# A change to a kernel

A Trainium2 kernel in raw Bass. Each change is traced through the code before it is run; then its result is given, and at the end why.

## The inputs

The reference program's inputs, by name, type and shape:

~~~text
x: float32 [8, 128, 128]
ctx_768: float32 [8, 128, 96]
mask_BxS_bf1: bool [8, 128]
mask_BxS2_bf1: bool [8, 128]
mask_BxS2_bk0: bool [8, 128]
L0_attn_Wq: float32 [128, 1024]
L0_attn_Wk: float32 [128, 1024]
L0_attn_Wv: float32 [128, 1024]
L0_attn_Wo: float32 [1024, 128]
L0_xattn_Wq: float32 [128, 512]
L0_xattn_Wk: float32 [96, 512]
L0_xattn_Wv: float32 [96, 512]
L0_xattn_Wout: float32 [512, 128]
L0_xattn_bout: float32 [128]
L0_ffn_router_w: float32 [8, 128]
L0_ffn_w1: float32 [8, 128, 512]
L0_ffn_b1: float32 [8, 512]
L0_ffn_w2: float32 [8, 512, 128]
L0_ffn_b2: float32 [8, 128]
L1_attn_Wq: float32 [16, 128, 64]
L1_attn_Wk: float32 [16, 128, 64]
L1_attn_Wv: float32 [16, 128, 64]
L1_attn_proj_w: float32 [128, 1024]
L1_attn_proj_b: float32 [128]
L1_xattn_Wq: float32 [128, 128]
L1_xattn_Wk: float32 [96, 128]
L1_xattn_Wv: float32 [96, 128]
L1_xattn_W_film_in: float32 [128, 256]
L1_xattn_b_film_in: float32 [256]
L1_xattn_W_film_out: float32 [128, 256]
L1_xattn_b_film_out: float32 [256]
L1_xattn_g_norm_in: float32 [128]
L1_xattn_b_norm_in: float32 [128]
L1_xattn_g_norm_out: float32 [128]
L1_xattn_b_norm_out: float32 [128]
L1_xattn_g_ffn: float32 [128]
L1_xattn_b_ffn: float32 [128]
L1_xattn_W1: float32 [128, 512]
L1_xattn_b1: float32 [512]
L1_xattn_W2: float32 [512, 128]
L1_xattn_b2: float32 [128]
L1_xattn_log_dt: float32 [128]
L1_xattn_A_re: float32 [128, 64]
L1_xattn_A_im: float32 [128, 64]
L1_xattn_C_re: float32 [128, 64]
L1_xattn_C_im: float32 [128, 64]
L1_xattn_D_skip: float32 [128]
L1_xattn_mod_gate: float32 []
L1_ffn_wqkv: float32 [2, 128, 1536]
L1_ffn_q_scale: float32 [2, 64]
L1_ffn_k_scale: float32 [2, 64]
L1_ffn_wo: float32 [2, 512, 128]
L1_ffn_ln_g: float32 [2, 128]
L1_ffn_ln_b: float32 [2, 128]
L1_ffn_w1: float32 [2, 128, 682]
L1_ffn_b1: float32 [2, 682]
L1_ffn_w2: float32 [2, 341, 128]
L1_ffn_b2: float32 [2, 128]
L2_attn_Wq: float32 [128, 128]
L2_attn_bq: float32 [128]
L2_attn_Wk: float32 [128, 128]
L2_attn_bk: float32 [128]
L2_attn_Wv: float32 [128, 128]
L2_attn_bv: float32 [128]
L2_attn_Wo: float32 [128, 128]
L2_attn_bo: float32 [128]
L2_attn_rel_k_emb: float32 [257, 8]
L2_attn_rel_v_emb: float32 [257, 8]
L2_xattn_Wq: float32 [128, 128]
L2_xattn_Wk: float32 [96, 128]
L2_xattn_Wv: float32 [96, 128]
L2_xattn_Wo: float32 [128, 128]
L2_ffn_gate_w: float32 [128, 8]
L2_ffn_w1: float32 [8, 128, 512]
L2_ffn_w2: float32 [8, 512, 128]
L3_attn_Wq_down: float32 [128, 1024]
L3_attn_Wk_down: float32 [128, 1024]
L3_attn_Wv_down: float32 [128, 1024]
L3_attn_Wq_up_c: float32 [64, 4]
L3_attn_Wq_up_e: float32 [64, 4]
L3_attn_Wk_up_c: float32 [64, 4]
L3_attn_Wk_up_e: float32 [64, 4]
L3_attn_Wv_up: float32 [64, 8]
L3_attn_Wc: float32 [128, 128]
L3_xattn_ln_x_g: float32 [96]
L3_xattn_ln_x_b: float32 [96]
L3_xattn_ln_l_g: float32 [128]
L3_xattn_ln_l_b: float32 [128]
L3_xattn_qn_g: float32 [64]
L3_xattn_kn_g: float32 [64]
L3_xattn_Wq: float32 [128, 128]
L3_xattn_Wkv: float32 [256, 96]
L3_xattn_Wlkv: float32 [256, 128]
L3_xattn_Wo: float32 [128, 128]
L3_xattn_bo: float32 [128]
L3_ffn_w_g: float32 [128, 8]
L3_ffn_c_fc: float32 [8, 128, 512]
L3_ffn_c_proj: float32 [8, 512, 128]
~~~

## The kernel

This version passes the check below. Parts that the changes do not touch are left out, as marked.

~~~python
import itertools
from contextlib import ExitStack
import numpy as np
import concourse.bass as bass
from concourse import mybir
LAYERS = (0, 1, 2, 3, 4, 5, 6, 7, 8, 9, 10, 11)
ALU = mybir.AluOpType
ACT = mybir.ActivationFunctionType
F32 = mybir.dt.float32
BF16 = mybir.dt.bfloat16
AX_X = mybir.AxisListType.X
ds = bass.ds
P = 128
B = 8
PAIRS = B // 2
D = 128
CTX = 96
# ... lines 18 to 21 left out
    def __init__(self, sem, names, base=0):
        self.sem, self.names, self.now, self.base = sem, list(names), 0, base
# ... lines 24 to 42 left out
    def at(self, name, it=0):
        place = self.names.index(name)
        if isinstance(it, int) and it == self.last_turn:
            place -= sum(n in self.left_out for n in self.names[:place])
        return (it + 1) * len(self.names) + (self.base + place + 1)
# ... lines 48 to 93 left out
        self.tensor, self.at = tensor, 0
# ... lines 95 to 106 left out
def layer_l0_xattn(core, tag, w):
    nc, ps, norm = core.nc, core.ps, NormInBlock(core, ready=2)
# ... lines 109 to 113 left out
    wq, wk, wv = w.take(H * K), w.take(H * K), w.take(H * K)
# ... lines 115 to 122 left out
    half = lambda h: slice(h * BANK, h * BANK + BANK)
    (ones_set, x_out, biased, filled, emptied, scores, tops, shifted, turned, exped, valued, inverse, normed, added) = (
        core.count(n) for n in (
            "ones_set", "x_out", "x_biased", "bank_filled", "bank_emptied", "attn_scores", "attn_tops", "attn_shifted",
# ... lines 127 to 138 left out
    with nc.Block(tag, no_gpsimd_drain=True) as block:
        @block.gpsimd
        def _(pool):
            nc.gpsimd.memset(vaug[:, :, :, K:K + 1], 1.0).then_inc(ones_set.sem, ones_set.up())
# ... lines 143 to 153 left out
        def _(pe):
# ... lines 155 to 162 left out
            def project(kind, n, m=0):
                out = bank()
                if kind == "k":
                    t = nc.tensor.matmul(out[:, :], wk[0:CTX, m * P:(m + 1) * P], core.ctxT[0:CTX, half(n)],
                                         start=True, stop=True)
                elif kind == "v":
                    t = nc.tensor.matmul(out[:, :], core.ctxT[0:CTX, n * P:(n + 1) * P], wv[0:CTX, :],
                                         start=True, stop=True)
                else:
                    for i in range(2):
                        t = nc.tensor.matmul(out[:, i * 2 * P:(i + 1) * 2 * P], wq[:, (2 * m + i) * P:(2 * m + i + 1) * P],
# ... lines 174 to 182 left out
            for n in TURNS:
# ... lines 184 to 212 left out
                if 0 <= n < B:
                    pe.wait_ge(emptied.sem, emptied.at(emptied_at["v", n]))
                    if n == 0:
                        pe.wait_ge(ones_set.sem, ones_set.at(0))
# ... lines 217 to 308 left out
        self.sem, self.raised, self.base = sem, 0, 0
    def up(self, by=1):
        self.raised += by
        return by
    def at(self, n, by=1):
        return self.base + (n + 1) * by
class NormInBlock:
    EVENTS = ("stats", "aggr", "eps", "rstd", "xn", "turned")
    def __init__(self, core, src=None, out=None, earlier=None, ready=0, begun=0):
        self.begun, self.skipped = begun, begun + (earlier.skipped if earlier is not None else 0)
        self.core, self.nc, self.ready = core, core.nc, ready
        self.src, self.out = core.x if src is None else src, core.xn if out is None else out
        self.counts = [core.count(f"norm_{n}") for n in self.EVENTS] if earlier is None else earlier.counts
        self.stats, self.aggr, self.eps, self.rstd, self.xn, self.turned = self.counts
# ... lines 323 to 329 left out
    def half(self, count, h):
        return count.at(self.past_of(count) + h)
# ... lines 332 to 335 left out
        nc, core = self.nc, self.core
# ... lines 337 to 342 left out
        core, half = self.core, B // 2
# ... lines 344 to 346 left out
        core, half = self.core, B // 2
# ... lines 348 to 351 left out
        core, half = self.core, B // 2
# ... lines 353 to 358 left out
        core, nc, rows = self.core, self.nc, slice(B // 2 * h, B // 2 * (h + 1))
# ... lines 360 to 365 left out
    def act_xn(self, act, h, offset, centred):
        act.wait_ge(centred.sem, centred.at(1))
        for b in range(B // 2 * h, B // 2 * (h + 1)):
            n = b - B // 2 * h
            self.nc.scalar.activation(self.out[:, b, :], self.src[:, b, :], ACT.Identity, bias=offset[:, n:n + 1],
                                      scale=self.core.ln_rstd[:, b:b + 1]).then_inc(self.xn.sem, self.xn.up())
# ... lines 372 to 379 left out
        core, half = self.core, B // 2
# ... lines 381 to 392 left out
class SmallHeads:
# ... lines 394 to 397 left out
    def __init__(self, core, c, wo, more=None, o=None):
        self.core, self.nc, self.wo = core, core.nc, wo
# ... lines 400 to 420 left out
    def values_in(self, h):
        return self.vaug[:, 4 * h:4 * h + 4, :, 0:8]
# ... lines 423 to 571 left out
        for i in range(4):
            a = self.nc.scalar.activation(self.shift[:, n % 4, i * P:(i + 1) * P], self.core.ps[n % 4][:, i * P:(i + 1) * P],
                                          ACT.Identity, bias=self.top[:, n % 4, i:i + 1])
        a.then_inc(self.differed.sem, self.differed.up())
    def act_exp(self, act, n, scale):
        act.wait_ge(self.turned.sem, self.turned.at(n))
        self.nc.scalar.activation(self.prob_of(n), self.by_head(self.core.ps[4 + n % 2][:, :]), ACT.Exp, scale=scale) \
            .then_inc(self.exped.sem, self.exped.up())
    def act_outT(self, act, b, bank):
        act.wait_ge(self.turned_out.sem, self.turned_out.at(b))
        self.nc.scalar.copy(self.o2[:, b % 2, :], self.core.ps[bank][:, 0:P]).then_inc(self.outT.sem, self.outT.up())
# ... lines 583 to 589 stand in the diff
            if 0 <= b - 1 < B:
# ... lines 591 to 596 stand in the diff
                for j in range(3):
                    self.act_exp(act, 4 * b + j, scale)
def layer_l2_xattn(core, tag, w):
    nc, ps, norm = core.nc, core.ps, NormInBlock(core, ready=1)
    ahead = NormInBlock(core, earlier=norm)
    c = Carve(core.scratch)
    wq, wk, wv, wo, of_four = w.take(P), w.take(P), w.take(P), w.take(D), w.take(4)
    sm = SmallHeads(core, c, wo)
    keys = c.take(BANK)
    ones_set, keys_made, values_made, keys_out, keys_read, keys_out1, values_out, x_out, queries_made, queries_out = (
        core.count(n) for n in ("ones_set", "keys_made", "values_made", "keys_out", "keys_read",
                                                "keys_out1", "values_out", "x_out", "queries_made", "queries_out"))
    keys_dve = core.count("moved")
    half = lambda h: slice(h * BANK, h * BANK + BANK)
    made = lambda bank: ps[bank][:, :].rearrange("p (b h d) -> p b h d", b=4, h=16)
    with nc.Block(tag, no_gpsimd_drain=True) as block:
        @block.gpsimd
        def _(pool):
            nc.gpsimd.memset(sm.vaug[:, :, :, 8:9], 1.0).then_inc(ones_set.sem, ones_set.up())
            for h in range(2):
                norm.pool(pool, h)
            pool.wait_ge(keys_read.sem, keys_read.at(0))
            for i in range(4):
                nc.gpsimd.tensor_scalar(sm.km[:, i, half(1)], keys, of_four[:, i:i + 1], None, ALU.mult) \
                    .then_inc(keys_out1.sem, keys_out1.up())
# ... lines 622 to 645 stand in the diff
                    pe.wait_ge(x_out.sem, x_out.at(1))
                    nc.tensor.matmul(ps[7][:, :], wq, core.xnT[:, half(1)], start=True, stop=True) \
                        .then_inc(queries_made.sem, queries_made.up())
                if b == 1:
                    pe.wait_ge(queries_out.sem, queries_out.at(1))
            def before_scores(b):
                if b == 0:
                    pe.wait_ge(keys_out.sem, keys_out.at(1))
                    pe.wait_ge(keys_dve.sem, keys_dve.at(1))
                    pe.wait_ge(queries_out.sem, queries_out.at(0))
                if b == B // 2:
                    pe.wait_ge(keys_out1.sem, keys_out1.at(3))
                    pe.wait_ge(queries_out.sem, queries_out.at(1))
            sm.pe(pe, lambda b, j: (core.ones_bf[32 * j:32 * j + 1, :],
                                    core.key_bias[32 * j:32 * j + 1, b * P:(b + 1) * P].unsqueeze(1)
                                    .broadcast_to([1, 4, P])), before_scores, at_step, amid)
        @block.scalar
        def _(act):
            core.load_table(ACT.Exp)
            act.wait_ge(*core.w_loaded[tag])
            act.wait_ge(keys_made.sem, keys_made.at(0))
            for i in range(2):
                nc.scalar.activation(sm.km[:, i, half(0)], ps[6][:, :], ACT.Identity, scale=of_four[:, i:i + 1]) \
                    .then_inc(keys_out.sem, keys_out.up())
# ... lines 670 to 693 stand in the diff
            norm.dve_xn(dve, 1)
            def late(b):
                if b == 0:
                    dve.wait_ge(queries_made.sem, queries_made.at(1))
                    dve.wait_ge(queries_out.sem, queries_out.at(0))
                    nc.vector.tensor_copy(sm.qT[:, half(1)], ps[7][:, :]).then_inc(queries_out.sem, queries_out.up())
            sm.dve(dve, lambda b: None, late, ahead, begin=True)
def layer_l3_attn(core, tag, w):
    nc, ps, norm = core.nc, core.ps, NormInBlock(core, ready=1)
    ahead = NormTwice(core, core.xn, earlier=norm)
# ... lines 704 to 707 left out
    sm = SmallHeads(core, c, wc)
# ... lines 709 to 711 left out
    (ones_set, eff_made, eff_out, x_out, made, rotated, k_summed, q_summed, keys_out, values_made, values_out) = (
        core.count(n) for n in ("ones_set", "eff_made", "eff_out", "x_out", "made", "rotated",
                                                "k_summed", "q_summed", "keys_out", "values_made", "values_out"))
    keys_dve, keys_pool = core.count("moved"), core.count("keys_out1")
    half = lambda h: slice(h * BANK, h * BANK + BANK)
# ... lines 717 to 719 left out
    with nc.Block(tag, no_gpsimd_drain=True) as block:
        @block.gpsimd
        def _(pool):
            nc.gpsimd.memset(sm.vaug[:, :, :, 8:9], 1.0).then_inc(ones_set.sem, ones_set.up())
# ... lines 724 to 739 left out
        def _(pe):
# ... lines 741 to 746 left out
            def project(h, n):
                nc.tensor.matmul(ps[MADE_BANKS[h][n]][:, :], ORDER[n], core.xnT[:, half(h)], start=True, stop=True) \
                    .then_inc(made.sem, made.up())
# ... lines 750 to 762 left out
            def values():
                pe.wait_ge(eff_out.sem, eff_out.at(2))
                for b in range(B):
                    v = nc.tensor.matmul(ps[VALUE_BANKS[b // 4]][:, b % 4 * P:(b % 4 + 1) * P],
                                         core.xnT[:, b * P:(b + 1) * P], eff_v, start=True, stop=True)
                    if b % 4 == 3:
                        v.then_inc(values_made.sem, values_made.up())
            def before_scores(b):
                if b == 0:
                    pe.wait_ge(q_summed.sem, q_summed.at(0))
                    pe.wait_ge(keys_out.sem, keys_out.at(1))
# ... lines 774 to 777 left out
            def at_step(b):
# ... lines 779 to 782 left out
                if b == 0:
                    values()
# ... lines 785 to 787 left out
                    pe.wait_ge(values_out.sem, values_out.at(1))
# ... lines 789 to 797 left out
        def _(act):
# ... lines 799 to 814 left out
            for i in range(2):
                nc.scalar.activation(sm.km[:, i, half(0)], keys[:, half(0)], ACT.Identity, scale=of_four[:, i:i + 1]) \
                    .then_inc(keys_out.sem, keys_out.up())
            act.wait_ge(ones_set.sem, ones_set.at(0))
            for h in range(2):
                act.wait_ge(values_made.sem, values_made.at(h))
                nc.scalar.copy(sm.values_in(h),
                               ps[VALUE_BANKS[h]][:, :].rearrange("p (b h d) -> p b h d", b=4, h=16)) \
                    .then_inc(values_out.sem, values_out.up())
            sm.act(act, 8 ** -0.5)
        @block.vector
        def _(dve):
            norm.dve(dve)
            def rotate(h, n):
                name, table = (("k", cos), ("ks", sin), ("q", cos), ("qs", sin))[n]
                dve.wait_ge(made.sem, made.at(4 * h + n))
# ... lines 831 to 863 left out
        self.core, self.nc, self.tag = core, core.nc, tag
# ... lines 865 to 867 left out
        self.picks, self.before = [c.take(B, 8) for _ in range(2)], [c.take(B, 8) for _ in range(2)]
# ... lines 869 to 871 left out
        at = 64 * n
# ... lines 873 to 882 left out
    def act(self, act):
        act.wait_ge(self.shifted.sem, self.shifted.at(0))
        self.nc.scalar.activation(self.prob, self.prob, ACT.Exp).then_inc(self.exped.sem, self.exped.up())
# ... lines 886 to 905 left out
class RouteToPlaces(Route):
# ... lines 907 to 909 left out
    TILES = -(-(LAST - FIRST) * CAP // P)
    ROWS = TILES * P
    LOW = -3.0e38
    def __init__(self, core, tag, c, w):
# ... lines 914 to 918 left out
        self.values, tops = lows[:, 0:B, :], lows[:, B:2 * B, :]
# ... lines 920 to 941 left out
    def dve_pick(self, link, k, values):
        nc, src = self.nc, self.values if k == 0 else self.left[0]
# ... lines 944 to 948 left out
        link(nc.vector.tensor_tensor(one[:, 4:, :], values, self.left[k][:, :, 0:8], ALU.not_equal))
# ... lines 950 to 964 left out
    def dve(self, dve):
# ... lines 966 to 970 left out
        link(nc.vector.tensor_copy(self.values[:, :, 0:8], scores))
        for b in range(B):
            m = nc.vector.max(self.top[:, b, :], self.values[:, b, 0:8])
# ... lines 974 to 994 left out
    at = width + 2 * BANK * e
    return buffer[:, at:at + BANK], buffer[:, at + BANK:at + 2 * BANK]
def mixture(core, tag, c, buffer, w1, w2, act_func, route, aside=None):
    nc, ps, x, norm = core.nc, core.ps, core.x, NormInBlock(core, ready=2, begun=3)
# ... lines 999 to 1006 left out
    half = lambda h: slice(h * BANK, h * BANK + BANK)
    x_out, up_made, up_out, down_made, added = (core.count(n) for n in (
        "x_out", "expert_up", "expert_act", "expert_down", "expert_added"))
# ... lines 1010 to 1029 left out
            def up(u):
                e, h = u // 2, u % 2
                if h == 0 and e < 2:
                    pe.wait_ge(core.expert_ahead[e], 32 * (EXPERTS_AHEAD.index(tag) + 1))
                elif h == 0:
                    pe.wait_ge(loads[e % 2].sem, loads[e % 2].at(e // 2 - 1, 32))
                for i in range(HC):
                    if u > 0:
                        pe.wait_ge(up_out.sem, up_out.at((u - 1) * HC + i))
                    nc.tensor.matmul(ps[UP_BANKS[i]][:, :], wa[e % 2][:, i * P:(i + 1) * P], core.xnT[:, half(h)],
                                     start=True, stop=True).then_inc(up_made.sem, up_made.up())
# ... lines 1041 to 1123 left out
def pick_top(nc, link, values, spare, top, out, k, low):
    link(nc.vector.memset(spare, low))
    link(nc.vector.tensor_copy(spare[:, :, 0:8], values))
# ... lines 1127 to 1133 left out
    link(nc.vector.tensor_tensor(out, values, spare[:, :, 0:8], ALU.not_equal))
# ... lines 1135 to 1138 left out
def layer_l3_ffn(core, tag, w, w1, w2):
    nc, ps, x, norm = core.nc, core.ps, core.x, NormInBlock(core, out=core.rows[:, :, 0:D], ready=2, begun=2)
# ... lines 1141 to 1143 left out
    CAP, FIRST, LAST, TILES = route.CAP, route.FIRST, route.LAST, route.TILES
# ... lines 1145 to 1157 left out
    made, back, sent = c.take(TILES, D), c.take(2 * B, D), c.take(TILES)
    assert c.at <= SCRATCH - B * (D + 1)
    half = lambda h: slice(h * BANK, h * BANK + BANK)
    flat = lambda ap: ap.rearrange("p a b -> p (a b)")
    groups = [slice(g, min(g + 4, TILES)) for g in range(0, TILES, 4)]
    x_out, up_made, up_out, down_made, added, filled, emptied = (core.count(n) for n in (
        "x_out", "expert_up", "expert_act", "expert_down", "expert_added", "bank_filled", "bank_emptied"))
# ... lines 1165 to 1177 left out
    with nc.Block(tag, no_gpsimd_drain=True) as block:
# ... lines 1179 to 1202 left out
        def _(pool):
# ... lines 1204 to 1222 left out
            for t in range(TILES):
# ... lines 1224 to 1229 left out
                nc.gpsimd.indirect_dma_start(core.made_dram, bass.IndirectOffsetOnAxis(core.sources[0:n, t:t + 1], 0),
                                             made[0:n, t, :], None).then_inc(stored.sem, stored.up(16))
        @block.tensor
        def _(pe):
            def up(j, chunks=range(HC)):
                e, h = jobs[j]
                if e < 2:
                    pe.wait_ge(core.expert_ahead[e], 32 * (EXPERTS_AHEAD.index(tag) + 1))
                else:
                    pe.wait_ge(load.sem, load.at(0, 64))
                tokens = takenT[:, (e - FIRST) * CAP:(e - FIRST) * CAP + CAP] if h is None else core.xnT[:, half(h)]
                for i in chunks:
                    if j > 0:
                        pe.wait_ge(up_out.sem, up_out.at((j - 1) * HC + i))
                    nc.tensor.matmul(ps[UP_BANKS[i]][:, 0:N(j)], wa[e][:, i * P:(i + 1) * P], tokens,
                                     start=True, stop=True).then_inc(up_made.sem, up_made.up())
# ... lines 1246 to 1301 left out
        def _(act):
# ... lines 1303 to 1327 left out
            for h in range(2):
                act.wait_ge(returned[2 * h + 1].sem, returned[2 * h + 1].at(0, 16))
                for n in range(B + 4 * h, B + 4 * h + 4):
                    nc.scalar.activation(back[:, n, :], back[:, n, :], ACT.Copy, scale=route.given[:, n:n + 1]) \
                        .then_inc(weighed.sem, weighed.up())
        @block.vector
        def _(dve):
            def add(j):
                e, h = jobs[j]
                bank = ps[Y_BANKS[j % 3]]
                if j == Z - 1:
                    for n, (_, width, tile, _) in enumerate(pieces(j)):
# ... lines 1340 to 1343 left out
                        nc.vector.tensor_copy(made[0:width, tile, :], ps[PART_BANKS[n]][0:width, 0:P]) \
# ... lines 1345 to 1347 left out
                if h is None:
# ... lines 1349 to 1351 left out
                    nc.vector.tensor_copy(flat(made[:, full_tile:full_tile + 2, :]), bank[:, full_at:full_at + 2 * P])
                    v = nc.vector.tensor_copy(made[part:part + HALF, half_tile, :],
# ... lines 1354 to 1403 left out
    nc, ps, norm = core.nc, core.ps, NormInBlock(core, ready=2, begun=3)
# ... lines 1405 to 1419 left out
    half = lambda h: slice(h * BANK, h * BANK + BANK)
    flat = lambda ap: ap.rearrange("p a b -> p (a b)")
    (chain, logits_done, shifted, exp_done, ready, turned, chosen, back, masked, counted, x_out, found,
     weighed, gathered, copied, up, gelu, down, down_out, filled, emptied, spread, added) = (
        core.count(n) for n in (
            "route_chain", "route_logits", "route_shifted", "route_exp", "route_by_token", "route_by_expert",
            "route_chosen", "route_gates", "route_picks", "route_counts", "x_out", "attn_tops",
            "attn_shifted", "attn_scores", "qk_out", "attn_projected", "attn_exped", "attn_valued", "attn_outs",
            "bank_filled", "bank_emptied", "attn_turned", "attn_added"))
    weights_loaded = [core.count(f"expert_weights{n}") for n in range(2)]
    turns = [("given", k, h) for k in range(3) for h in range(2)] + [("out", k, h) for k in range(3) for h in range(2)]
    at = {1: {0: turns[0], 1: turns[1]}, 2: {0: turns[2], 1: turns[3]}, 3: {0: turns[4], 1: turns[5]},
          5: {0: turns[6], 1: turns[7]}, 7: {0: turns[8], 1: turns[9]}, 9: {0: turns[10], 1: turns[11]}}
# ... lines 1433 to 1604 left out
def layer_l0_attn(core, tag, w):
    nc, ps, norm = core.nc, core.ps, NormInBlock(core)
# ... lines 1607 to 1610 left out
    both = c.take(2 * CH, D)
# ... lines 1612 to 1614 left out
    half = lambda h: slice(h * BANK, h * BANK + BANK)
    chunks = lambda n: slice(4 * n, 4 * n + 4)
    by_chunk = lambda ap: ap.rearrange("p (a b) -> p a b", a=4)
    (x_out, weights_made, weights_out, keys_made, tops, exped, turned, turned_dve, turned_act, sums_made, sums_dve,
     sums_act, heads_made, inverse, scaled, joined, joined_out, projected, added) = (
        core.count(n) for n in (
            "x_out", "keys_out1", "keys_out", "keys_made", "attn_tops", "attn_exped", "attn_turned", "qk_out",
            "exped_left", "queries_made", "queries_out", "attn_shifted", "attn_scores", "attn_inverse", "attn_normed",
# ... lines 1623 to 1787 left out
class BestKeys:
    H, TOP, SLOTS = 4, 32, 3
    def __init__(self, core, c, spare, first):
        self.core, self.nc, self.first = core, core.nc, first
# ... lines 1792 to 1797 left out
        kept.at = SCRATCH - (SLOTS + 1) * H * P
        assert c.at <= kept.at
        self.e_left0, self.left = kept.take(H, P), kept.take(SLOTS * H, P)
        self.tops, self.removed, self.negated = (core.count(n) for n in ("values_made", "removed", "negated"))
# ... lines 1802 to 1825 left out
def layer_l1_attn(core, tag, w):
    nc, ps, norm = core.nc, core.ps, NormInBlock(core)
# ... lines 1828 to 1831 left out
    wq, wk, wv = w.take(H * K), w.take(H * K), w.take(H * K)
# ... lines 1833 to 1835 left out
    values = c.take(4 * 16, K).rearrange("p (r s) d -> p r s d", r=4)
# ... lines 1837 to 1843 left out
    following.at = 7 * P
    film_bias = following.take(4 * P)
    following.at = core.width["l1_xattn"]
# ... lines 1847 to 1853 left out
    half = lambda h: slice(h * BANK, h * BANK + BANK)
    (x_out, filled, emptied, emptied_dve, stored, loaded0, loaded1, scores, tops, exped, inverse, scaled, turned,
     copied, valued, outs, added, chained, keys_made, keys_out, queries_made, queries_out, first_eps, first_rstd, cleared,
     third_exped, third_left, third_copied, headed, begun) = (
        core.count(n) for n in (
            "x_out", "bank_filled", "bank_emptied", "attn_back", "v_stored", "v_loaded0", "v_loaded1",
            "attn_scores", "attn_tops", "attn_exped", "attn_inverse", "attn_normed", "attn_turned",
            "attn_shifted", "attn_valued", "attn_outs", "attn_added", "chained", "keys_made", "keys_out",
            "queries_made", "queries_out", "mean_out", "film_out", "attn_projected", "exped_left", "kept", "values_out", "inputs_ready", "differed"))
# ... lines 1863 to 1895 left out
        emptied_by.update((name, (count.sem, count.at(n))) for n, name in enumerate(names))
    def placed(u, m, src):
        dst, first, scale = (qT, 4 * (m - 4), K ** -0.5) if m < 8 else (kT, 4 * (m - 8), 1.0)
        return (dst[:, u % 2, :, :].rearrange("p s (t i) -> p s t i", i=H)[:, :, :, first:first + 4],
                src[:, :].rearrange("p (i s t) -> p s t i", i=4, t=8), scale)
    with nc.Block(tag, no_gpsimd_drain=True) as block:
        @block.sync
        def _(sp):
            for b in range(B):
# ... lines 1905 to 1914 left out
                sp.dma_start(values[:, b % 4, :, :], src).then_inc(loaded[b % 2].sem, loaded[b % 2].up(16))
# ... lines 1916 to 1951 left out
        def _(pe):
# ... lines 1953 to 2015 left out
            def prepare_second_pair(n, out):
# ... lines 2017 to 2020 left out
                if n == 13:
                    pe.wait_ge(x_out.sem, x_out.at(2))
                    nc.tensor.matmul(out[:, 0:2 * P], wq_next, core.xnT[:, 2 * P:4 * P], start=True, stop=True) \
                        .then_inc(queries_made.sem, queries_made.up())
# ... lines 2025 to 2030 left out
            for n in TURNS:
# ... lines 2032 to 2040 left out
                if n == STEPS - 1:
                    pe.wait_ge(keys_out.sem, keys_out.at(0))
# ... lines 2043 to 2085 left out
                if 0 <= n < STEPS:
# ... lines 2087 to 2093 left out
                    if n in (12, 13, 14):
                        pe.wait_ge(*((x_out.sem, x_out.at(2)), (keys_out.sem, keys_out.at(0)),
# ... lines 2096 to 2112 left out
            pe.wait_ge(keys_out.sem, keys_out.at(1))
# ... lines 2114 to 2116 left out
        def _(act):
# ... lines 2118 to 2130 left out
            def next_keys():
                act.wait_ge(keys_made.sem, keys_made.at(1))
                nc.scalar.copy(keys_next[:, half(1)], ps[S_BANKS[1]][:, :]).then_inc(keys_out.sem, keys_out.up())
# ... lines 2134 to 2203 left out
        def _(dve):
# ... lines 2205 to 2236 left out
            for n in TURNS:
# ... lines 2238 to 2262 left out
                for u, m in projections(n):
                    if by_dve(("in", u, m)):
# ... lines 2265 to 2272 left out
                        else:
                            out, src, scale = placed(u, m, src)
# ... lines 2275 to 2309 left out
                if n == 12:
                    dve.wait_ge(keys_made.sem, keys_made.at(0))
                    nc.vector.tensor_copy(keys_next[:, 2 * P:4 * P], ps[O_BANKS[1]][:, 0:2 * P]).then_inc(keys_out.sem, keys_out.up())
                if n == 13:
                    dve.wait_ge(queries_made.sem, queries_made.at(0))
# ... lines 2315 to 2319 left out
    def __init__(self, core, out, earlier=None, ready=0):
        super().__init__(core, out=out, earlier=earlier, ready=ready)
        self.first, self.chained = core.count("norm_first"), core.count("chained")
    def pool(self, pool, h):
        core, tt, rows = self.core, self.nc.gpsimd.tensor_tensor, slice(B // 2 * h, B // 2 * (h + 1))
# ... lines 2325 to 2336 left out
def layer_l3_xattn(core, tag, w):
    nc, ps = core.nc, core.ps
# ... lines 2339 to 2352 left out
    norm = NormTwice(core, core.xn, ready=2)
    ahead = NormInBlock(core, out=core.rows[:, :, 0:D], earlier=norm)
    half = lambda h: slice(h * BANK, h * BANK + BANK)
# ... lines 2356 to 2365 left out
        core.count(n) for n in (
            "ones_set", "qk_turned", "keys_out1", "keys_made", "values_made", "values_out", "squared", "reduced",
            "summed", "rooted", "united", "turned_half", "keys_out", "x_out", "x_biased", "qk_made", "made_squared",
            "made_reduced", "made_clamped", "made_rooted", "added_half", "keys_read", "queries_out", "queries_made",
            "qk_out", "attn_scores", "attn_tops", "attn_shifted", "attn_turned", "attn_exped", "attn_valued",
            "attn_inverse", "attn_normed", "attn_turned_out", "attn_outT", "attn_projected", "attn_added"))
    TURNS = range(-2, STEPS + 1)
    with nc.Block(tag, no_gpsimd_drain=True) as block:
        @block.gpsimd
        def _(pool):
            nc.gpsimd.memset(vaug[:, :, :, :, K:K + 1], 1.0).then_inc(ones_set.sem, ones_set.up())
            nc.gpsimd.memset(power, -0.5).then_inc(ones_set.sem, ones_set.up())
            for h in range(2):
                norm.pool(pool, h)
            pool.wait_ge(ones_set.sem, ones_set.at(1))
# ... lines 2381 to 2398 left out
        def _(pe):
# ... lines 2400 to 2418 left out
            def make(s):
# ... lines 2420 to 2426 left out
                t.then_inc(made.sem, made.up())
# ... lines 2428 to 2434 left out
            for s in TURNS:
                if 0 <= s < STEPS:
                    pe.wait_ge(queries_out.sem, queries_out.at(2 * s + 1))
                    if s % 2 == 0:
                        pe.wait_ge(keys_out.sem, keys_out.at(s // 2))
                    if s == 0:
                        pe.wait_ge(values_out.sem, values_out.at(1))
# ... lines 2442 to 2471 left out
                if 0 <= s < STEPS:
                    for h in range(H):
# ... lines 2474 to 2476 left out
                        else:
                            pe.wait_ge(keys_out.sem, keys_out.at(1))
# ... lines 2479 to 2512 left out
        def _(act):
# ... lines 2514 to 2527 left out
            act.wait_ge(ones_set.sem, ones_set.at(0))
            def take_keys(n):
                act.wait_ge(keys_turned.sem, keys_turned.at(n))
                nc.scalar.activation(kT[:, in_half(n), 0:P], ps[2 + n][:, :].rearrange("p (b t) -> p b t", b=4),
                                     ACT.Copy, scale=gk).then_inc(keys_out.sem, keys_out.up())
            for s in TURNS:
# ... lines 2534 to 2540 left out
                if 0 <= s + 2 < STEPS:
                    act.wait_ge(made.sem, made.at(s + 2))
# ... lines 2543 to 2550 left out
                if 0 <= s < STEPS:
                    for h in range(H):
                        act.wait_ge(turned.sem, turned.at(2 * s + h))
                        nc.scalar.activation(prob[:, h, :, :], ps[2 + h][:, :].rearrange("p (n t) -> p n t", n=4), ACT.Exp,
                                             scale=K ** -0.5) \
# ... lines 2556 to 2561 left out
                if s == -2:
                    for n in range(2):
                        act.wait_ge(values_made.sem, values_made.at(n))
                        nc.scalar.copy(vaug[:, in_half(n), 0, :, 0:K],
                                       ps[n][:, :].rearrange("p (b h k) -> p b h k", b=4, h=2)) \
                            .then_inc(values_out.sem, values_out.up())
# ... lines 2568 to 2642 left out
def layer_l2_attn(core, tag, w):
    nc, ps, norm = core.nc, core.ps, NormInBlock(core, ready=2)
    ahead = NormInBlock(core, earlier=norm)
    c = Carve(core.scratch)
    wq, wk, wv, wo, of_four, bq, bk = w.take(P), w.take(P), w.take(P), w.take(D), w.take(4), w.take(16), w.take(1)
# ... lines 2648 to 2651 left out
    sm = RelativeHeads(core, c, wo, more=Carve(core.xnT), o=outs)
# ... lines 2653 to 2656 left out
    after = sm.shift.rearrange("p n k -> p (n k)")
# ... lines 2658 to 2673 left out
        core.count(n) for n in ("ones_set", "x_out", "queries_made", "keys_made", "values_made",
                                "queries_out", "keys_read", "keys_out", "values_out", "rel_made", "rel_out_act",
                                "rel_out_dve", "x_biased", "relv_made", "relv_turned", "relv_normed"))
    half = lambda h: slice(h * BANK, h * BANK + BANK)
    with nc.Block(tag, no_gpsimd_drain=True) as block:
        @block.gpsimd
        def _(pool):
            nc.gpsimd.memset(sm.vaug[:, :, :, 8:9], 1.0).then_inc(ones_set.sem, ones_set.up())
# ... lines 2682 to 2684 left out
            for h in range(2):
                pool.wait_ge(keys_read.sem, keys_read.at(h))
                for i in range(4):
                    nc.gpsimd.tensor_scalar(sm.km[:, i, half(h)], keys[:, half(h)], of_four[:, i:i + 1], None,
                                            ALU.mult).then_inc(keys_out.sem, keys_out.up())
# ... lines 2690 to 2699 left out
        def _(pe):
            def values(h):
                for b in range(4 * h, 4 * h + 4):
                    v = nc.tensor.matmul(ps[2 + h][:, b % 4 * P:(b % 4 + 1) * P], core.xnT[:, b * P:(b + 1) * P],
                                         wv, start=True, stop=True)
                v.then_inc(values_made.sem, values_made.up())
# ... lines 2706 to 2708 left out
            for h in range(2):
# ... lines 2710 to 2715 left out
                nc.tensor.matmul(ps[4 + h][:, :], wq, core.xnT[:, half(h)], start=True, stop=True) \
                    .then_inc(queries_made.sem, queries_made.up())
            values(1)
            for n in range(8):
# ... lines 2720 to 2723 left out
                if HEAD_BANKS[n] in (2, 3):
                    pe.wait_ge(values_out.sem, values_out.at(HEAD_BANKS[n] - 2))
# ... lines 2726 to 2760 left out
            pe.wait_ge(keys_out.sem, keys_out.at(3))
# ... lines 2762 to 2768 left out
            for b in range(B + 1):
# ... lines 2770 to 2788 left out
                if b + 1 < B:
                    if b + 1 == B // 2:
                        pe.wait_ge(keys_out.sem, keys_out.at(7))
# ... lines 2792 to 2823 left out
        def _(act):
# ... lines 2825 to 2828 left out
            for h in range(2):
# ... lines 2830 to 2832 left out
                if h == 0:
                    act.wait_ge(queries_made.sem, queries_made.at(0))
# ... lines 2835 to 2862 left out
        def _(dve):
# ... lines 2864 to 2868 left out
            dve.wait_ge(queries_made.sem, queries_made.at(1))
            nc.vector.tensor_scalar(sm.qT[:, half(1)], ps[5][:, :], bq1, None, ALU.add) \
                .then_inc(queries_out.sem, queries_out.up())
            dve.wait_ge(ones_set.sem, ones_set.at(0))
            for h in range(2):
                dve.wait_ge(values_made.sem, values_made.at(h))
                nc.vector.tensor_tensor(sm.values_in(h), ps[2 + h][:, :].rearrange("p (b h d) -> p b h d", b=4, h=16),
                                        bv.rearrange("p (h d) -> p h d", d=8).unsqueeze(1).broadcast_to([P, 4, 16, 8]),
                                        ALU.add).then_inc(values_out.sem, values_out.up())
# ... lines 2878 to 2910 left out
def layer_l1_ffn(core, tag, w):
    nc, ps = core.nc, core.ps
# ... lines 2913 to 2922 left out
    res, xn2, xn2T, moved = c.take(B, D), c.take(2, D), c.take(B * P), c.take(2, HF)
# ... lines 2924 to 2962 left out
    with nc.Block(tag, no_gpsimd_drain=True) as block:
        @block.gpsimd
        def _(pool):
            nc.gpsimd.memset(power, -0.5).then_inc(ones_set.sem, ones_set.up())
            nc.gpsimd.memset(vaug[:, :, :, K:K + 1], 1.0).then_inc(ones_set.sem, ones_set.up())
# ... lines 2968 to 2973 left out
            pool.wait_ge(ones_set.sem, ones_set.at(0))
# ... lines 2975 to 3022 left out
        def _(pe):
# ... lines 3024 to 3045 left out
            def project_values(d, b):
                g = 8 * d + b
                if b == 1:
                    pe.wait_ge(values_out.sem, values_out.at(g - 1))
                nc.tensor.matmul(ps[A_BANKS[0]][:, :], core.xnT[:, b * P:(b + 1) * P], wqkv[d][:, 2 * BANK:3 * BANK],
                                 start=True, stop=True).then_inc(values_made.sem, values_made.up())
# ... lines 3052 to 3060 left out
            def score(d, b):
                g = 8 * d + b
                pe.wait_ge(values_out.sem, values_out.at(min(g + 1, 8 * d + 7)))
# ... lines 3064 to 3122 left out
            def up(d, h, i):
                n, m = chunk_at(d, h, i), WIDTHS[i]
                if n >= 2:
                    pe.wait_ge(gated.sem, gated.at(n - 2))
                pe.wait_ge(taken.sem, taken.at(hand_at(d, (5, 8)[h])))
                for part in range(2):
                    mm = nc.tensor.matmul(ps[GATED_BANKS[h][i][part]][0:m, :],
                                          w1[d][:, part * HID + i * P:part * HID + i * P + m], xn2T[:, half(h)],
                                          start=True, stop=True)
                mm.then_inc(up_made.sem, up_made.up())
# ... lines 3133 to 3204 left out
        def _(act):
# ... lines 3206 to 3215 left out
            def copy_values(g):
                act.wait_ge(values_made.sem, values_made.at(g))
                nc.scalar.copy(vaug[:, g % 3, :, 0:K], by_dim(ps[A_BANKS[0]][:, :])).then_inc(values_out.sem, values_out.up())
# ... lines 3219 to 3229 left out
            def scale(g):
# ... lines 3231 to 3245 left out
            act.wait_ge(ones_set.sem, ones_set.at(1))
# ... lines 3247 to 3589 left out
def top_attention(core, tag, c, spare, toe, wq, wk, wv, film, film_bias, gate, g_in, b_in, u, scale_out, shift_out):
# ... lines 3591 to 3619 left out
    with nc.Block(tag, no_gpsimd_drain=True) as block:
# ... lines 3621 to 3668 left out
        def _(pe):
# ... lines 3670 to 3674 left out
            def open_film(b):
                if b == 0:
                    pe.wait_ge(values_out.sem, values_out.at(1))
# ... lines 3678 to 3689 left out
            for b in range(B):
                m = nc.tensor.matmul(ps[VALUE_BANKS[b // 4]][:, b % 4 * P:(b % 4 + 1) * P], core.ctxT[0:CTX, b * P:(b + 1) * P],
                                     wv[0:CTX, :], start=True, stop=True)
                if b % 4 == 3:
                    m.then_inc(values_made.sem, values_made.up())
            norm.pe(pe, 1, TURN_BANK)
            pe.wait_ge(x_out.sem, x_out.at(0))
            nc.tensor.matmul(ps[QUERY_BANK][:, :], wq, core.xnT[:, half(1)], start=True, stop=True) \
                .then_inc(queries_made.sem, queries_made.up())
            score(4)
            for t in range(2, B + 2):
# ... lines 3701 to 3708 left out
                else:
                    pe.wait_ge(values_out.sem, values_out.at(0))
# ... lines 3711 to 3733 left out
        def _(act):
            act.wait_ge(*core.w_loaded["l1_xattn"])
            def take_film(b):
# ... lines 3737 to 3741 left out
                for n in range(1 if b == LAST else 2):
                    scale, shift = ((film_in[:, 0, :], film_in[:, 1, :]), (scale_out[:, b, :], shift_out[:, b, :]))[n]
# ... lines 3744 to 3783 left out
            for n in range(2):
                act.wait_ge(values_made.sem, values_made.at(n))
                nc.scalar.copy(v[:, in_half(n), :].rearrange("p b d -> p (b d)"), ps[VALUE_BANKS[n]][:, :]) \
                    .then_inc(values_out.sem, values_out.up())
# ... lines 3788 to 3791 left out
            act.wait_ge(queries_made.sem, queries_made.at(0))
# ... lines 3793 to 4055 left out
def layer_l1_xattn(core, tag, w):
    c = Carve(core.scratch)
    wq, wk, wv = w.take(P), w.take(P), w.take(P)
# ... lines 4059 to 4158 left out
def xpos_tables():
# ... lines 4160 to 4162 left out
    scale = ((half + 0.4 * 64) / (1.4 * 64))[None, :] ** ((t - P // 2) / 32.0)[:, None]
    cos, sin = np.tile(np.cos(fr), 2), np.concatenate([-np.sin(fr), np.sin(fr)], -1)
    scale = np.tile(scale, 2)
# ... lines 4166 to 4170 left out
def build(nc, x_in, ctx_in, ctxk_in, masks_in, text_in, ssm_in, out, weights, experts):
    names = [LAYER_NAMES[n] for n in LAYERS]
    with ExitStack() as ctx:
# ... lines 4174 to 4236 left out
        with nc.Block("start", no_gpsimd_drain=True) as block:
            @block.sync
            def _(sp):
# ... lines 4240 to 4243 left out
                sp.dma_start(core.ctxT[:CTX, :], ctx_in).then_inc(core.inputs_loaded, 16)
# ... lines 4245 to 4329 left out
~~~

## The check

Each version is built for the chip and then run in the instruction-level simulator with its race detector on. The run must end, and the outputs must be finite and agree with the reference within bounds. A version can fail by a data race, a semaphore race, a deadlock, NaN or inf, wrong values, a read of memory that it has not written, or a refusal by the build. The simulator fills memory that was never written with NaN and refuses most reads of bytes that still belong to an earlier tile.

## Change 1, to the kernel above

~~~diff
--- before.py
+++ after.py
@@ -583,7 +583,7 @@
     def act_outs(self, act, b):
         act.wait_ge(self.valued.sem, self.valued.at(b))
         self.nc.scalar.copy(self.oT, self.core.ps[6][:, :]).then_inc(self.outs.sem, self.outs.up())
-    def act(self, act, scale):
+    def act(self, act, scale, behind_shift=lambda b: None):
         for b in range(B + 2):
             if 0 <= b - 2 < B:
                 self.act_outT(act, b - 2, 7)
@@ -591,6 +591,7 @@
                 self.act_exp(act, 4 * b - 1, scale)
             if b < B:
                 self.act_shift(act, 4 * b)
+            behind_shift(b)
             if 0 <= b - 1 < B:
                 self.act_outs(act, b - 1)
             if b < B:
@@ -622,24 +623,28 @@
             ahead.pool(pool, 0)
         @block.tensor
         def _(pe):
+            def values(h):
+                for b in range(4 * h, 4 * h + 4):
+                    v = nc.tensor.matmul(ps[5 + h][:, b % 4 * P:(b % 4 + 1) * P], core.ctxT[0:CTX, b * P:(b + 1) * P],
+                                         wv[0:CTX, :], start=True, stop=True)
+                v.then_inc(values_made.sem, values_made.up())
             pe.wait_ge(*core.w_loaded[tag])
             for h in range(2):
                 nc.tensor.matmul(ps[6 + h][:, :], wk[0:CTX, :], core.ctxT[0:CTX, half(h)], start=True, stop=True) \
                     .then_inc(keys_made.sem, keys_made.up())
                 if h == 0:
                     norm.pe(pe, 0, 4)
-            pe.wait_ge(x_out.sem, x_out.at(0))
-            nc.tensor.matmul(ps[0][:, :], wq, core.xnT[:, half(0)], start=True, stop=True) \
-                .then_inc(queries_made.sem, queries_made.up())
-            for b in range(B):
-                v = nc.tensor.matmul(ps[5 - b // 4][:, b % 4 * P:(b % 4 + 1) * P], core.ctxT[0:CTX, b * P:(b + 1) * P],
-                                     wv[0:CTX, :], start=True, stop=True)
-                if b % 4 == 3:
-                    v.then_inc(values_made.sem, values_made.up())
+                    values(0)
+                    pe.wait_ge(x_out.sem, x_out.at(0))
+                    nc.tensor.matmul(ps[0][:, :], wq, core.xnT[:, half(0)], start=True, stop=True) \
+                        .then_inc(queries_made.sem, queries_made.up())
             def at_step(b):
                 if b == 0:
+                    values(1)
                     pe.wait_ge(keys_read.sem, keys_read.at(0))
                     norm.pe(pe, 1, 7)
+                    pe.wait_ge(values_out.sem, values_out.at(0))
+                if b == 1:
                     pe.wait_ge(values_out.sem, values_out.at(1))
             def amid(b):
                 if b == 0:
@@ -670,24 +675,27 @@
                 if i == 0:
                     act.wait_ge(norm.turned.sem, norm.turned.at(0))
                     nc.scalar.copy(core.xnT[:, half(0)], ps[4][:, :]).then_inc(x_out.sem, x_out.up())
+            def take_values(h):
+                act.wait_ge(values_made.sem, values_made.at(h))
+                nc.scalar.copy(sm.values_in(h), made(5 + h)).then_inc(values_out.sem, values_out.up())
+            def behind_shift(b):
+                if b == 0:
+                    take_values(1)
+                    act.wait_ge(norm.turned.sem, norm.turned.at(1))
+                    nc.scalar.copy(core.xnT[:, half(1)], ps[7][:, :]).then_inc(x_out.sem, x_out.up())
+            act.wait_ge(ones_set.sem, ones_set.at(0))
+            take_values(0)
             act.wait_ge(queries_made.sem, queries_made.at(0))
             nc.scalar.copy(sm.qT[:, half(0)], ps[0][:, :]).then_inc(queries_out.sem, queries_out.up())
-            act.wait_ge(ones_set.sem, ones_set.at(0))
-            for h in range(2):
-                act.wait_ge(values_made.sem, values_made.at(h))
-                nc.scalar.copy(sm.values_in(h), made(5 - h)).then_inc(values_out.sem, values_out.up())
             act.wait_ge(keys_made.sem, keys_made.at(1))
             nc.scalar.copy(keys, ps[7][:, :]).then_inc(keys_read.sem, keys_read.up())
-            act.wait_ge(norm.turned.sem, norm.turned.at(1))
-            nc.scalar.copy(core.xnT[:, half(1)], ps[7][:, :]).then_inc(x_out.sem, x_out.up())
-            sm.act(act, 8 ** -0.5)
+            sm.act(act, 8 ** -0.5, behind_shift)
         @block.vector
         def _(dve):
             norm.dve_xn(dve, 0)
             norm.dve_stats(dve, 1)
             dve.wait_ge(*core.w_loaded[tag])
             dve.wait_ge(keys_made.sem, keys_made.at(0))
-            dve.wait_ge(keys_out.sem, keys_out.at(1))
             for i in range(2, 4):
                 nc.vector.tensor_scalar(sm.km[:, i, half(0)], ps[6][:, :], of_four[:, i:i + 1], None, ALU.mult) \
                     .then_inc(keys_dve.sem, keys_dve.up())
~~~

### Trace

1. The hunks, in order.
- `SmallHeads.act` gains `behind_shift`, default a no-op.
- `behind_shift(b)` is called after `act_shift(act, 4 * b)` and before `act_outs(act, b - 1)`.
- PE: `values(h)` writes `ps[5 + h]` (before: `ps[5 - b // 4]`, banks 5 and 4). `values(0)` and the first query matmul (`ps[0]`) move ahead of the second keys matmul (`ps[7]`). `values(1)` moves into `at_step(0)` and writes `ps[6]`. The wait on `values_out` splits: `at(0)` in step 0, `at(1)` in step 1.
- ACT: `take_values(h)` reads `made(5 + h)`. `take_values(0)` runs before the `qT` copy. `take_values(1)` and the `xnT` half 1 copy from `ps[7]` move into `behind_shift(0)`.
- DVE: `dve.wait_ge(keys_out.sem, keys_out.at(1))` is removed.

2. The default argument. `layer_l3_attn` calls `sm.act(act, 8 ** -0.5)` with two arguments and gets the no-op. That layer issues the same instructions as before.

3. Semaphore values. `at(n)` is `base + (n + 1) * by`. Relative to base, `keys_made` is 1 after the `ps[6]` matmul and 2 after the `ps[7]` matmul. `keys_out` is 1 after ACT's `i = 0` activation and 2 after `i = 1`. `values_made` is 1 after `values(0)` and 2 after `values(1)`, each on the last matmul of four. `values_out` is raised twice by ACT alone, in the order h = 0, 1. `x_out` is 1 for half 0 and 2 for half 1. The totals per layer equal the old ones, so the bases of later layers do not move.

4. The removed wait: what did it order? ACT does
`act.wait_ge(keys_made.sem, keys_made.at(0))`, then for i = 0, 1
`nc.scalar.activation(sm.km[:, i, half(0)], ps[6][:, :], ACT.Identity, ...)`.
DVE does `dve.wait_ge(keys_made.sem, keys_made.at(0))`, then for i = 2, 3
`nc.vector.tensor_scalar(sm.km[:, i, half(0)], ps[6][:, :], ...)`.
The outputs are different slices of `km`: i = 0, 1 against i = 2, 3. The inputs are the same: the whole of bank 6, all 128 partitions. Both are reads. The removed wait for `keys_out` = 2 held DVE's first read until ACT's second read had completed.

5. Do two reads of one bank need an order? The Trainium skill, page "PSUM — Partial Sum Buffer", states that any two different engines on one bank and quadrant at the same time raise `PSUM_COLLISION`. It names a ScalarE read against a VectorE read among the measured pairs, and says colliding readers mostly receive wrong data. Full-partition operands share all four quadrants. So the pair needs an order.

6. Does another line order the pair? Before its `ps[6]` reads DVE runs `norm.dve_xn(dve, 0)`, `norm.dve_stats(dve, 1)`, the `w_loaded` wait and the `keys_made` wait. The bodies of the two norm methods are left out. ACT's printed program bounds what they could carry. Ahead of the second read ACT issues `load_table`, two waits, the activation `i = 0` (raises `keys_out`), the wait on `norm.turned.at(0)` and the `xnT` copy (raises `x_out`). `keys_out` and `x_out` are local counts of the layer and are not handed to `norm`. The read `i = 1` signals only `keys_out`, and after the change DVE has no printed wait on it. DVE's reads are therefore not behind ACT's read `i = 1`.

7. The reverse direction. ACT's read `i = 1` follows the wait on `norm.turned.at(0)`, raised by `norm.pe(pe, 0, 4)`, which depends at most on DVE's `dve_xn(dve, 0)` work. That work precedes DVE's `ps[6]` reads in program order and says nothing about their completion. DVE's reads raise `keys_dve`, and the only printed wait on it is PE's in `before_scores(0)`. ACT never waits on it ahead of its reads. Neither direction is ordered: ACT's reads and DVE's reads of bank 6 are concurrent on every schedule as far as semaphores go. The timing is also close: DVE reaches its reads after `dve_xn(0)` and the stats, while ACT's second read follows the transposes fed by the same `dve_xn(0)`. This is a PSUM bank conflict.

8. `values(0)` into `ps[5]`. It is issued right after `norm.pe(pe, 0, 4)`, columns 0–127 for b = 0 up to 384–511 for b = 3. The old code also put half 0 in bank 5. ACT's `xnT` copy reads bank 4, a different bank. `wv` is covered by the `w_loaded` wait that precedes all PE work; `ctxT` is loaded in block "start", and PE read it in this layer before the change too. ACT reads bank 5 after `values_made.at(0)` and `ones_set.at(0)`. PE's next use follows `values_out.at(0)` in `at_step(0)`. Closed.

9. `values(1)` into `ps[6]`. This overwrites the keys of half 0, which ACT and DVE read. The waits that protect them are `keys_out.at(1)` and `keys_dve.at(1)` in `before_scores(0)`. If `sm.pe` calls `before_scores(0)` ahead of `at_step(0)`, the write is ordered. If not, PE has only `x_out.at(0)` behind it, which covers ACT's `i = 0` read and nothing of DVE's. The body of `sm.pe` is left out, so this stays open.

10. Bank 6 afterwards. `act_outs` reads `ps[6]` after `valued.at(b)`, so PE writes bank 6 again inside `sm.pe`. `take_values(1)` must finish first. `at_step(1)` waits on `values_out.at(1)`. ACT's first `act_outs` falls in trip b = 1, after `behind_shift(0)`. Where PE's first such write sits relative to `at_step(1)` is left out.

11. Bank 7. The sequence is the keys matmul (`keys_made` = 2), ACT's copy to `keys` (`keys_read` = 1), `norm.pe(pe, 1, 7)` behind `keys_read.at(0)`, ACT's copy behind `norm.turned.at(1)` (`x_out` = 2), the query matmul in `amid(0)` behind `x_out.at(1)`, and DVE's copy behind `queries_made.at(1)`. Every link has its wait.

12. A cycle? Ahead of the loop, PE waits on `x_out.at(0)`, raised by ACT before anything that needs later PE work. ACT then needs `values_made` = 1, `queries_made` = 1 and `keys_made` = 2, issued by PE in that order. In trip 0 ACT runs `act_shift(0)`, which needs scores, before `take_values(1)`, which needs `at_step(0)`. PE in `at_step(0)` waits only on `keys_read.at(0)` and `values_out.at(0)`, both raised before `sm.act`. `amid(0)` waits on `x_out.at(1)`, which needs `act_shift(0)` to have passed. That holds if the scores of step 0 precede `amid(0)`; those lines are left out. The printed lines show no cycle.

13. Legality and space. The new operands are the same kinds as before: PE writes PSUM, ACT reads PSUM. No buffer is added.

14. Weighing. The unordered ACT and DVE reads of bank 6 follow from printed lines, exist on every schedule, and come at the start of `layer_l2_xattn`, ahead of the open points of steps 9, 10 and 12. The open point of step 9 would also be a data race. The remaining doubt is whether the detector reports a read against a read on one bank; the check lists PSUM bank conflicts among data races. The forecast is a failure by a data race on bank 6.

Verdict before the run: it fails with a data race (chance of passing: 10 in 100).

### Result

The version failed with a data race.

~~~text
PsumBankConflict: PSUM bank conflict (core 0): DVE READ(bank) and the earlier Activation READ(bank) both use PSUM bank 6, partitions 0-31, and nothing orders them: the earlier instruction is Activation instruction #857 and engine DVE is only synchronized with Activation instructions through #853.
Prior Instruction I-10851 : ACT Activation out=[dt.float32@scratch_set+2048:[[25088, 128], [1, 512]]] in=[dt.float32@bank_set+3072:[[4096, 128], [1, 512]], 0, dt.float32@weights1_set+513:[[7680, 128], [1, 1]], 0] func=ActivationFunctionType.Identity  update:S[keys_out]++1
Current Instruction I-11022 : DVE TensorScalarPtr wait:S[keys_made]>=21 out=[dt.float32@scratch_set+3072:[[25088, 128], [1, 512]]] in=[dt.float32@bank_set+3072:[[4096, 128], [1, 512]], dt.float32@weights1_set+514:[[7680, 128], [1, 1]]] op0=AluOpType.mult reverse0=False op1=AluOpType.bypass reverse1=False apply_transpose=False is_tensor_scalar_addr=False is_scalar_tensor_tensor=False is_tensor_tensor_scan=False negate_second_output=False  update:S[moved]++1
~~~

## Trying a fix

Steps 4 to 7 found this: Activation #857 reads bank 6 with scale column 513 (`i = 1`), DVE column 514 (`i = 2`), synchronized only through #853. The deleted line is the fault; the repair here holds DVE until `keys_out` counts both ACT reads.

~~~diff
--- before.py
+++ after.py
@@ -697,4 +697,5 @@
             dve.wait_ge(*core.w_loaded[tag])
             dve.wait_ge(keys_made.sem, keys_made.at(0))
+            dve.wait_ge(keys_out.sem, keys_out.at(1))
             for i in range(2, 4):
                 nc.vector.tensor_scalar(sm.km[:, i, half(0)], ps[6][:, :], of_four[:, i:i + 1], None, ALU.mult) \
~~~

`keys_out.at(1)` is reached only when ACT's second bank 6 read is complete, so DVE's reads follow both. No count changes, and ACT's reads need only DVE work that precedes the wait, so no cycle is added. The remaining risk is `values(1)` in bank 6: it is safe if `before_scores(0)` precedes `at_step(0)` in `sm.pe`, which is likely but left out. Later uses of bank 6 rest on left-out lines too. Chance of passing: 83 in 100.

The patched version passed the check.

The run confirms that restoring the one wait removes the report and that the rest of the change passes with it; it was not run on a chip. The patch is a cure: it orders the two readers themselves. It gives up only the hunk that let DVE start beside ACT. The forecast's no-cycle claim and its order of `before_scores(0)` and `at_step(0)` lean on left-out norm and `sm.pe` bodies; the pass does not show that order.

## Why change 1 failed

Two different engines on one PSUM bank and quadrant need an order, even when both only read: the Trainium skill, page "PSUM — Partial Sum Buffer", states it. Before the change `dve.wait_ge(keys_out.sem, keys_out.at(1))` gave that order. On a chip the fault shows when the two reads overlap in time: that page reports `PSUM_COLLISION` and mostly wrong data for colliding readers.

The trace in hindsight. Steps 4 to 7 decided it, with the right cause. One clause of step 14 is false: the printed check does not list PSUM bank conflicts among data races; only the result shows that the conflict counts as one. Step 12's claim that PE in `at_step(0)` waits only on two counts passes over `norm.pe(pe, 1, 7)`, whose body is left out.

Steps 6 and 7 rested partly on left-out norm bodies, so step 14 says too much with "follow from printed lines". That `keys_out` and `x_out` are not handed to `norm` is no proof in step 6: `norm` holds `core`, from which counts are taken by name. The message confirms that nothing there orders the pair. The timing remark in step 7 was a guess, not run. The doubt in step 14 is settled: a read against a read on one bank is reported.

The word "Closed" in step 8 was not earned from printed lines: where PE next writes bank 5 relative to `at_step(0)` stands in the left-out `sm.pe`. Steps 9, 10 and 12 rested on the left-out `sm.pe`. The patched version keeps `values(1)` into `ps[6]` and `behind_shift` unchanged and passes, so the check finds no race or deadlock there. Those were open doubts, not second faults.

To carry over. When a change removes a wait between two engines, check whether both access the same PSUM bank and quadrant, by reads or writes, and whether anything else orders them: a wait that guards no data dependency may be the only order between two users of one bank, even two readers.
